# A change to a kernel

A Trainium2 kernel in raw Bass. Each change is traced through the code before it is run; then its result is given, and at the end why.

## The inputs

From the reference program:

~~~python
kernel_name = 'mk_prb_d2_jaxref_r4_8b3d3a'
~~~

The reference program's inputs, by name, type and shape:

~~~text
L0_attn_x: float32 [8, 1024, 256]
L0_attn_Wq: float32 [256, 256]
L0_attn_Wk: float32 [256, 256]
L0_attn_Wv: float32 [256, 256]
L0_attn_Wo: float32 [256, 256]
L0_ffn_W_gate: float32 [256, 8]
L0_ffn_b_gate: float32 [8]
L0_ffn_W1: float32 [8, 256, 256]
L0_ffn_b1: float32 [8, 256]
L0_ffn_W2: float32 [8, 256, 256]
L0_ffn_b2: float32 [8, 256]
L1_attn_Wq: float32 [256, 256]
L1_attn_Wk: float32 [256, 256]
L1_attn_Wv: float32 [256, 256]
L1_attn_Wo: float32 [256, 256]
L1_attn_bo: float32 [256]
L1_ffn_We: float32 [8, 256, 256]
L1_ffn_be: float32 [8, 256]
L1_ffn_Wg: float32 [256, 8]
L1_ffn_bg: float32 [8]
~~~

## The kernel

This version passes the check below. Parts that the changes do not touch are left out, as marked.

~~~python
from contextlib import ExitStack
import concourse.bass as bass
from concourse import mybir
F32 = mybir.dt.float32
BF16 = mybir.dt.bfloat16
I32 = mybir.dt.int32
ALU = mybir.AluOpType
ACT = mybir.ActivationFunctionType
AX_X = mybir.AxisListType.X
P = 128
BANK = 512
NB, T, D = 8, 1024, 256
H, DH = 16, 16
E = 8
GR = 16
EPS = 1e-5
TINY = 1e-12
LOWEST = -3.0e38
LAYERS = 2
NT = T // P
KD = D // P
GH = 4
NG = H // GH
HS = 32
VW = DH + 1
VROW = H * VW + HS - VW
CH = T // BANK
HT = NT // CH
NP = 2 * KD
STACK = 6 * DH
# ... lines 31 to 38 left out
NSETS = CH * NG
# ... lines 40 to 43 left out
def pieces_of(n):
    c = n // NG
    return [(j, t, a, min(a + BANK, (t + 1) * P)) for a in range(0, (c + 1) * BANK, BANK)
            for j in range(GH) for t in range(c * HT, (c + 1) * HT)]
PIECES = [(n, k) for n in range(NSETS) for k in range(len(pieces_of(n)))]
PER_STEP = len(PIECES) // NU
MAX0 = -10
TURN = [MAX0 + (max(i for i, (m, _) in enumerate(PIECES) if m == n) + 1) // PER_STEP for n in range(NSETS)]
assert len(PIECES) == PER_STEP * NU and all(a + 1 < b for a, b in zip(TURN, FIRST))
NTILE = 2 * T // P + E - 1
SLOTS = NTILE * P
# ... lines 55 to 80 stand in the diff
    return q if rest == 0 and 0 <= q < NR else None
def at_step(g, steps):
    keys = steps.items() if isinstance(steps, dict) else enumerate(steps)
    return [(k, run_at(g, d)) for k, d in keys if run_at(g, d) is not None]
def unit(g):
    q, u = divmod(g, NU)
    return (q, u) if 0 <= q < NR else None
# ... lines 88 to 93 left out
def tile_hidden(g):
    tile = tile_turned(g, 1)
    return tile if tile and layer(tile[0]) == 0 else None
def tile_out(g, later=0):
    for stage, of in ((1, 1), (2, 0)):
        tile = tile_turned(g, stage + later)
        if tile and layer(tile[0]) == of:
            return tile
    return None
def set_ended(g):
    return [(q, n) for n, q in at_step(g, [u + 2 for u in LAST])]
# ... lines 105 to 112 left out
DIAG_NO = {u: n for n, u in enumerate(u for u in range(NU) if is_diag(u))}
NDIAG = len(DIAG_NO)
MXRING, STRING = 3, 4
def uses():
    mx, st = {}, {}
    for g in range(BEGIN, NR * NU + END - NU):
        if tile_turned(g):
            st["tokens", *tile_turned(g)] = len(st)
        work = maxima_at(g)
        turns = at_step(g, TURN)
# ... lines 123 to 135 stand in the diff
                    mx["proj", q, c, n] = len(mx)
                for t, q in at_step(g, VALUES):
# ... lines 138 to 147 stand in the diff
        for _, q in at_step(g, [GATE_ROWS]):
            mx["pos", q] = len(mx)
            for c in range(CH):
                mx["gateT", q, c] = len(mx)
    return mx, st
MX, ST = uses()
def attention_moe_kernel(nc, A, out):
    ctx = ExitStack()
    with ctx:
        def sb(name, shape, dt=F32):
            return ctx.enter_context(nc.sbuf_tensor(name, shape, dt))
        def sem(name):
            return ctx.enter_context(nc.semaphore(name))
        wqk = [sb(f"wqk{l}", [P, 2, KD, D]) for l in range(LAYERS)]
        wvg = [sb(f"wvg{l}", [P, KD, D + E]) for l in range(LAYERS)]
        wo = [sb(f"wo{l}", [P, KD, D]) for l in range(LAYERS)]
        wbias = [sb(f"wbias{l}", [P, D]) for l in range(LAYERS)]
        bg = [sb(f"bg{l}", [P, E]) for l in range(LAYERS)]
# ... lines 166 to 169 left out
        ys = sb("ys", [P, YRING, D])
        yk = sb("yk", [P, GRING, D])
        x = sb("x", [P, 2, NT, D])
        xn = sb("xn", [P, NT, D])
        xnT = sb("xnT", [P, KD, T])
        parts = sb("parts", [P, KD, 2, 3, BANK], BF16)
        rest = sb("rest", [P, 2, BANK])
        k_first = sb("k_first", [P, NG, GH, BANK], BF16)
        k_second = sb("k_second", [P, 2, GH, BANK], BF16)
        qs = sb("qs", [P, NG, GH, BANK], BF16)
        v = sb("v", [P, 2, NT, VROW])
        probs = sb("probs", [P, 2, GH, BANK])
# ... lines 182 to 189 stand in the diff
        osum = sb("osum", [P, 2, HT, GH])
        stats = sb("stats", [P, NT, 6])
        mv = sb("mv", [P, NT, 2])
        rstd = sb("rstd", [P, NT])
# ... lines 194 to 200 stand in the diff
        gs = sb("gs", [P, NT, E])
        gtot = sb("gtot", [P, NT])
        ginv = sb("ginv", [P, NT])
        rank = graw
        gate = sb("gate", [P, NT, GR])
        cgt = sb("cgt", [P, NT, E, E])
        cge = sb("cge", [P, NT, E, E])
        earlier = sb("earlier", [P, E, E])
        before = sb("before", [P, P], BF16)
        ones = sb("ones", [P, P], BF16)
        steps = sb("steps", [P, E, NT])
        tile_no = sb("tile_no", [P, NTILE, E])
# ... lines 213 to 217 left out
        base = sb("base", [P, E])
# ... lines 219 to 227 left out
        w_dram = [nc.dram_tensor(f"w_tiles{l}", (E * P, n), F32, kind="Internal").ap()
                  for l, n in enumerate((W_ALL, KD * D))]
        xg_dram = [nc.dram_tensor(f"x_slots{c}", (SLOTS, D), F32, kind="Internal").ap() for c in range(2)]
# ... lines 231 to 236 left out
        w_attn = [sem(f"w_attn{l}") for l in range(LAYERS)]
        wqk_ready = sem("wqk_ready")
        w_packed = [sem(f"w_packed{l}") for l in range(LAYERS)]
        slots_clear = sem("slots_clear")
        cleared = sem("cleared")
        consts = sem("consts")
        x_loaded = [[sem(f"x_loaded{b}{c}") for c in range(CH)] for b in range(2)]
        x_stored = [[sem(f"x_stored{b}{c}") for c in range(CH)] for b in range(2)]
        stat_ready = sem("stat_ready")
        rstd_ready = sem("rstd_ready")
        xn_ready = sem("xn_ready")
        mx_full = sem("mx_full")
        mx_read = sem("mx_read")
# ... lines 250 to 267 left out
        combined = sem("combined")
        msplit_ready = sem("msplit_ready")
        mrow_loaded = sem("mrow_loaded")
        masked = sem("masked")
        probs_used = sem("probs_used")
        o_read = sem("o_read")
# ... lines 274 to 280 stand in the diff
        block = ctx.enter_context(nc.Block())
        PROGRAM = range(BEGIN, NR * NU + END - NU)
        def apart(eng):
            eng.sem_inc(waits_passed, 1)
# ... lines 285 to 293 left out
            def link(ins):
                count[0] += 1
                ins.then_inc(s, 1)
                eng.wait_ge(s, count[0])
# ... lines 298 to 303 left out
        def _(sp):
            def load(dst, src, s):
                sp.dma_start(dst, src).then_inc(s, 16)
            def load_attention(l):
                load(wqk_raw[l][:, 0], A["wk"][l].rearrange("(k p) n -> p k n", p=P), w_attn[l])
                load(wqk_raw[l][:, 1], A["wq"][l].rearrange("(k p) n -> p k n", p=P), w_attn[l])
                load(wvg[l][:], A["wvg"][l].rearrange("(k p) n -> p k n", p=P), w_attn[l])
                load(wo[l][:], A["wo"][l].rearrange("(k p) n -> p k n", p=P), w_attn[l])
                load(wbias[l][:], A["wbias"][l], w_attn[l])
                load(bg[l][:], A["bg"][l].partition_broadcast(P), w_attn[l])
            def x_rows(q, c):
                return x[:, q % 2, c * HT:(c + 1) * HT]
            def load_x(q, c):
                sp.dma_start(x_rows(q, c),
                             A["x"][batch(q)].rearrange("(c t p) d -> c p t d", p=P, c=CH)[c]).then_inc(x_loaded[q % 2][c], 16)
            def store_x(q, c):
                sp.wait_ge(mx_read, mx_done("y", q, 2 * c + 1))
                sp.wait_ge(combined, q * NPICK + (c + 1) * NPICK // CH)
                sp.dma_start(out[batch(q)].rearrange("(c t p) d -> c p t d", p=P, c=CH)[c],
                             x_rows(q, c)).then_inc(x_stored[q % 2][c], 16)
            def store_parts(q, c, tile):
                for m in range(2):
                    sp.wait_ge(parts_ready, parts_no(q, c, 2 * tile + m) + 1)
                    for half_tile in range(2):
                        rows = slice(half_tile * DH * GH, (half_tile + 1) * DH * GH)
                        sp.dma_start(qk_dram[q % 2, c, 2 * tile + half_tile, m].rearrange("a p t -> p a t"),
                                     parts[rows, tile, m]).then_inc(qk_stored[tile], 16)
            def load_stack(q, n, m, buf, s):
                c, g = n // NG, n % NG
                sp.wait_ge(qk_stored[g // 2], (q * CH + c + 1) * 64)
                src = qk_dram[q % 2, c, g, m].rearrange("a (d h) t -> (a d) (h t)", h=GH)
                row = 0
                for a, b in BLOCKS[m]:
                    rows = (b - a) * DH
                    sp.dma_start(buf[row:row + rows].rearrange("p h t -> p (h t)"),
                                 src[a * DH:b * DH]).then_inc(s, 16)
                    row += rows
            def scores_done(q, n):
                if q >= 0:
                    sp.wait_ge(st_read, st_done("unit", q, LAST[n], GH - 1))
# ... lines 344 to 353 left out
            def load_maxima(q, n):
                sp.wait_ge(mx_read, mx_done("turn", q, n))
                for a in range(MROWS):
                    row = qs[STACK + a:STACK + a + 1, n % NG].rearrange("p h (n q) -> p (h n) q", q=P)
                    sp.dma_start(row, mT[a * GH * HT:(a + 1) * GH * HT, :]).then_inc(mrow_loaded, 16)
            def load_tokens(q, t):
                m = tile_no_of(q, t)
                if t == 0:
                    sp.wait_ge(scattered, (q + 1) * NPICK * 16)
                if m >= XRING:
                    sp.wait_ge(st_full, st_done("tokens", *divmod(m - XRING, NTILE)))
                sp.dma_start(xg[:, m % XRING], xg_dram[q % 2][t * P:(t + 1) * P]).then_inc(xg_loaded[m % XRING], 16)
            def load_weights(q, t):
                m = tile_no_of(q, t)
                l = layer(q)
                if t == 0:
                    sp.wait_ge(experts_ready, q + 1)
                    sp.wait_ge(w_packed[l], 16 * (3 if l == 0 else 1) * E)
                if m >= WRING:
                    sp.wait_ge(st_full, st_done("out", *divmod(m - WRING, NTILE)))
                width = W_ALL if l == 0 else KD * D
                e = sp.value_load(expert[0:1, q % 2, t:t + 1], min_val=0, max_val=E - 1)
                sp.dma_start(wt[:, m % WRING, 0:width], w_dram[l][bass.ds(e * P, P)]).then_inc(wt_loaded[m % WRING], 16)
            def store_tile(q, t):
                m = tile_no_of(q, t)
                sp.wait_ge(st_read, st_done("out", q, t))
                sp.dma_start(y_dram[q % 2][t * P:(t + 1) * P], ys[:, m % YRING]).then_inc(y_stored[m % YRING], 16)
            def step(g):
                if tile_out(g, 1):
                    store_tile(*tile_out(g, 1))
                if tile_turned(g, -2):
# ... lines 385 to 391 stand in the diff
                        store_parts(q, c, n // 2)
                for n, q in at_step(g, LOAD_Q):
                    load_q(q, n)
                for n, q in at_step(g, LOAD_K):
                    load_k(q, n)
                for c, q in at_step(g, STORE):
                    if layer(q) == LAYERS - 1:
                        store_x(q, c)
                for c, q in at_step(g, LOAD_X):
                    if q >= 2 and layer(q) == 0:
                        sp.wait_ge(x_stored[q % 2][c], 16 * (batch(q) // 2))
                        load_x(q, c)
            for c in range(CH):
                load_x(0, c)
            load_attention(0)
            for c in range(CH):
# ... lines 408 to 417 stand in the diff
                for b in range(2):
                    sp.wait_ge(x_stored[b][c], 16 * (NB // 2))
        @block.gpsimd
        def _(pool):
            link = own_chain(pool, pool_done)
            def deviations(q, c):
                ts = slice(c * HT, (c + 1) * HT)
                pool.wait_ge(stat_ready, q * CH + c + 1)
                link(pool.tensor_scalar(rstd[:, ts], mv[:, ts, 1], EPS, None, ALU.add))
# ... lines 427 to 433 stand in the diff
                    in_=xn[:, a // 2], in_offset=None).then_inc(scattered, 16)
            def gather(q, a):
                m = q * NPICK + a
# ... lines 437 to 440 left out
                need(pool, combined, m - GRING + 1)
# ... lines 442 to 445 left out
            def causal(q, u):
                pool.wait_ge(st_read, st_done("unit", q, u, GH - 1))
                tri = probs[:, u % 2, :, 0:P]
                pool.affine_select(out=tri, in_=tri, compare_op=ALU.is_ge, fill=0.0, base=0,
                                   pattern=[[0, GH], [1, P]], channel_multiplier=-1).then_inc(masked, 1)
            def low_parts(q, c, n):
                pool.wait_ge(mid_ready, parts_no(q, c, n) + 1)
                m = 2 if n % 2 == 0 else 0
                pool.tensor_tensor(parts[:, n // 2, n % 2, m], rest[:, n % 2], parts[:, n // 2, n % 2, 1],
                                   ALU.subtract).then_inc(parts_ready, 1)
            def step(g):
                for c, q in at_step(g, DEVIATIONS):
                    deviations(q, c)
                if unit(g) and is_diag(unit(g)[1]):
                    causal(*unit(g))
                for (c, n), q in at_step(g - 1, PROJ):
                    low_parts(q, c, n)
                for a, q in at_step(g, SCATTER):
                    scatter(q, a)
# ... lines 465 to 522 stand in the diff
            def exponentials(q, u, j):
                w = unit_cols(u)[1]
                if j == 0:
                    need(act, probs_used, q * NU + u - 1)
                ps = full("unit", q, u, j)
                act.activation(probs[:, u % 2, j, 0:w], ps[:, 0:w], ACT.Exp, scale=DH ** -0.5).then_inc(st_read, 1)
# ... lines 529 to 541 left out
            def take_result(q, t):
# ... lines 543 to 546 left out
                act.activation(ys[:, m % YRING], ps[:, 0:D], ACT.Copy).then_inc(st_read, 1)
            def take_set(q, n):
                act.wait_ge(probs_used, q * NU + LAST[n] + 1)
                if (q, n) != (0, 0):
                    last = divmod(q * NSETS + n - 1, NSETS)
                    act.wait_ge(mx_full, mx_done("set", *last))
                act.activation(oraw[:], po[:], ACT.Copy).then_inc(o_read, 1)
            def take_x(q, c, k):
                ps = full("xT", q, c, k)
                act.activation(xnT[:, k, c * BANK:(c + 1) * BANK], ps[:], ACT.Copy).then_inc(st_read, 1)
# ... lines 557 to 562 left out
            def middle_parts(q, c, n):
                act.wait_ge(mx_read, mx_done("proj", q, c, n))
                act.activation(parts[:, n // 2, n % 2, 1], rest[:, n % 2], ACT.Copy).then_inc(mid_ready, 1)
            def take_values(q, t):
                if q == 0 and t == 0:
                    act.wait_ge(consts, 2)
# ... lines 569 to 575 left out
                act.activation(graw[:, t], ps[:, D:D + E], ACT.Copy).then_inc(st_read, 1)
            def take_output(q, c, k):
# ... lines 578 to 581 left out
                act.activation(attn[:, k], ps[:], ACT.Copy).then_inc(st_read, 1)
            def step(g):
                if tile_turned(g):
                    take_tokens(*tile_turned(g))
                if unit(g):
                    exponentials(*unit(g), 0)
                for q, n in set_ended(g):
                    take_set(q, n)
                if tile_hidden(g):
# ... lines 591 to 596 stand in the diff
                    high_parts(q, c, n)
                for t, q in at_step(g, VALUES):
# ... lines 599 to 606 stand in the diff
                    exponentials(*unit(g), 3)
                for _, q in at_step(g, [GATES + 1]):
                    if layer(q) == 1:
                        act.wait_ge(logits_ready, q // 4 * 2 + q % 2 + 1)
                        act.activation(graw[:], gs[:], ACT.Exp).then_inc(gexp_ready, 1)
# ... lines 612 to 619 stand in the diff
            def full(*key):
                dve.wait_ge(mx_full, MX[key] + 1)
                return pmx[MX[key] % MXRING]
            def statistics(q, c, half_chunk):
                ts = range(c * HT + half_chunk * 2, c * HT + half_chunk * 2 + 2)
                if half_chunk == 0:
# ... lines 626 to 631 stand in the diff
                link(ins)
                for t in ts:
                    ins = dve.bn_aggr(mv[:, t], stats[:, t])
                if half_chunk:
                    ins.then_inc(stat_ready, 1)
            def normalise(q, c, half_chunk):
                if half_chunk == 0:
                    dve.wait_ge(rstd_ready, q * CH + c + 1)
                    if q >= 1 and c == 0:
                        dve.wait_ge(scattered, q * NPICK * 16)
                for t in range(c * HT + half_chunk * 2, c * HT + half_chunk * 2 + 2):
                    dve.tensor_scalar(xn[:, t], x[:, q % 2, t], mv[:, t, 0:1], rstd[:, t:t + 1], ALU.subtract,
                                      ALU.mult).then_inc(xn_ready, 1)
            def maximum(q, n, k):
                j, t, a, b = pieces_of(n)[k]
                col = j * HT + t % HT
                if k == 0 and q * NSETS + n >= 2:
                    dve.wait_ge(msplit_ready, q * NSETS + n - 1)
                src = full("max", q, n, k)[:, 0:b - a]
                if b < (t + 1) * P:
                    dve.tensor_reduce(rmax0[:, col:col + 1], src, AX_X, ALU.max).then_inc(mx_read, 1)
                else:
                    if a:
                        dve.wait_ge(mx_read, mx_done("max", q, n, k - GH * HT))
                    dve.tensor_tensor_reduce(
                        out=src, in0=src, in1=mask[:, BANK - (b - a):BANK], op0=ALU.add,
                        op1=ALU.max, scale=1.0, scalar=rmax0[:, col:col + 1] if a else LOWEST,
                        accum_out=rmax[:, n % 2, col:col + 1]).then_inc(mx_read, 1)
            def gates(q, part):
                l = layer(q)
                tile_e = lambda a: a[:].unsqueeze(2).broadcast_to([P, NT, E])
                value, picked = gs[:], gate[:, :, 0:E]
# ... lines 664 to 669 stand in the diff
                elif part == 1 and l == 1:
                    link(dve.tensor_reduce(gtot[:], value, AX_X, ALU.max))
                elif part == 2 and l == 1:
                    dve.tensor_tensor(value, value, tile_e(gtot), ALU.subtract).then_inc(logits_ready, 1)
# ... lines 674 to 701 left out
                elif part == 13 and l == 1:
                    link(dve.reciprocal(ginv[:], gtot[:]))
                    dve.tensor_tensor(picked, picked, tile_e(ginv), ALU.mult).then_inc(gate_ready, 1)
                elif part == 14:
                    dve.wait_ge(mx_read, mx_done("pos", q))
# ... lines 707 to 740 left out
                elif part == 25:
                    dve.tensor_scalar(expert[:, q % 2, 0:NTILE], tsum[:], -1.0, None, ALU.add).then_inc(experts_ready, 1)
            def attention_output(q, n):
                g, c = n % NG, n // NG
                if n == NG:
                    dve.wait_ge(st_full, st_done("oT", q, 0, KD - 1))
                if n == 0 and q >= 1:
                    dve.wait_ge(st_full, st_done("oT", q - 1, CH - 1, KD - 1))
                src = full("set", q, n)[:].rearrange("p (t h d) -> p t h d", h=GH, d=HS)
                total = osum[:, n % 2]
                link(dve.tensor_scalar(total, src[:, :, :, DH], TINY, None, ALU.max))
                link(dve.reciprocal(total, total))
                dst = otok[:, :, g * GH * DH:(g + 1) * GH * DH]
                dve.tensor_tensor(dst.rearrange("p t (h d) -> p t h d", d=DH), src[:, :, :, 0:DH],
                                  total.unsqueeze(3).broadcast_to([P, HT, GH, DH]),
                                  ALU.mult).then_inc(mx_read, 1)
            def add_attention(q, b):
                if b == 2:
                    dve.wait_ge(combined, (q + 1) * NPICK)
                ps = full("y", q, b)
                rows = x[:, q % 2, 2 * b:2 * b + 2].rearrange("p t d -> p (t d)")
                dve.tensor_tensor(rows, ps[:], rows, ALU.add).then_inc(mx_read, 1)
            def combine(q, a):
                m = q * NPICK + a
                dve.wait_ge(gathered[m % GRING], 16 * (m // GRING + 1))
                if a == 0:
                    dve.wait_ge(mx_read, mx_done("y", q, 1))
                if a % 2:
                    dve.wait_ge(combined, m)
                row = x[:, q % 2, a // 2]
                dve.scalar_tensor_tensor(out=row, in0=yk[:, m % GRING], scalar=gpick[:, q % 2, a:a + 1],
                                         in1=row, op0=ALU.mult, op1=ALU.add).then_inc(combined, 1)
# ... lines 773 to 782 stand in the diff
                dve.tensor_copy(mT[:], ps[:].bitcast(BF16)[0:MROWS * GH * HT, 0:P]).then_inc(mx_read, 1)
            def split_projection(q, c, n):
                p = parts_no(q, c, n)
                dve.wait_ge(hi_ready, p + 1)
                need(dve, parts_ready, p - 1)
                m = 0 if n % 2 == 0 else 2
                dve.tensor_tensor(rest[:, n % 2], pmx[MX["proj", q, c, n] % MXRING][:],
                                  parts[:, n // 2, n % 2, m], ALU.subtract).then_inc(mx_read, 1)
            def take_places(q):
                ps = full("pos", q)
# ... lines 793 to 828 stand in the diff
                dve.wait_ge(w_attn[l], 96)
                for m in range(2):
                    for k in range(KD):
# ... lines 832 to 843 stand in the diff
            pe.wait_ge(consts, 1)
            def mx(*key):
                need(pe, mx_read, MX[key] - MXRING + 1)
                return pmx[MX[key] % MXRING]
            def st(*key):
                need(pe, st_read, ST[key] - STRING + 1)
                return pst[ST[key] % STRING]
            def scores(q, u, j):
# ... lines 852 to 857 stand in the diff
                keys = k_first[:, n % NG] if k < HT else k_second[:, n % 2]
                pe.matmul(ps[:, 0:w], keys[0:SROWS, j, k % HT * P:(k % HT + 1) * P],
                          qs[0:SROWS, n % NG, j, a:a + w], start=True, stop=True).then_inc(st_full, 1)
# ... lines 861 to 868 stand in the diff
                if k == GH * HT:
                    pe.wait_ge(k_second_loaded[n % 2], (2 * q + (n - NG) // 2 + 1) * 48)
                bk = mx("max", q, n, k)
                keys = k_first[:, n % NG] if a == 0 else k_second[:, n % 2]
                pe.matmul(bk[:, 0:b - a], qs[0:STACK, n % NG, j, t % HT * P:(t % HT + 1) * P],
                          keys[0:STACK, j, 0:b - a], start=True, stop=True).then_inc(mx_full, 1)
# ... lines 875 to 881 left out
            def hidden(q, t):
                m = tile_no_of(q, t)
                pe.wait_ge(wt_loaded[m % WRING], 16 * (m // WRING + 1))
                pe.wait_ge(st_read, st_done("tokens", q, t))
                ps = st("hidden", q, t)
                for j in range(KD):
                    for k in range(KD):
                        a = k * D + j * P
                        mm = pe.matmul(ps[:, j * P:(j + 1) * P], wt[:, m % WRING, a:a + P], xgT[:, m % 2, k],
                                       start=(k == 0), stop=(k == KD - 1))
                mm.then_inc(st_full, 1)
            def expert_out(q, t):
                m = tile_no_of(q, t)
                if layer(q) == 0:
                    pe.wait_ge(st_read, st_done("hidden", q, t))
# ... lines 897 to 906 left out
            def attend(q, u):
# ... lines 908 to 912 left out
                else:
                    pe.wait_ge(st_read, st_done("unit", q, u, GH - 1))
# ... lines 915 to 921 left out
            def turn(ps, src, k):
# ... lines 923 to 925 left out
            def turn_maxima(q, n):
                pe.wait_ge(msplit_ready, q * NSETS + n + 1)
                bk = mx("turn", q, n)
                pe.transpose(bk[:].bitcast(BF16)[0:MROWS * GH * HT, 0:P], mparts[:], identb[:]).then_inc(mx_full, 1)
            def turn_set(q, n):
                pe.wait_ge(o_read, q * NSETS + n + 1)
                bk = mx("set", q, n)
                for t in range(HT):
                    mm = pe.transpose(bk[:, t * P:(t + 1) * P], oraw[:, t * P:(t + 1) * P], ident[:])
                mm.then_inc(mx_full, 1)
            def turn_output(q, c):
                pe.wait_ge(mx_read, mx_done("set", q, (c + 1) * NG - 1))
                for k in range(KD):
                    turn(st("oT", q, c, k), otok, k)
            def project_output(q, b):
                c, l = b // 2, layer(q)
                pe.wait_ge(st_read, st_done("oT", q, c, KD - 1))
                pe.wait_ge(mx_read, mx_done("gateT", q, CH - 1))
                ps = mx("y", q, b)
# ... lines 945 to 951 stand in the diff
                                       wo[l][:, k], start=False, stop=(k == KD - 1), skip_group_check=True)
                mm.then_inc(mx_full, 1)
            def find_places(q):
                pe.wait_ge(picks_ready, q + 1)
                ps = mx("pos", q)
                pe.matmul(ps[:, 0:NT * E], before[:], picks[:].rearrange("p t e -> p (t e)"), start=True, stop=False,
# ... lines 958 to 980 left out
            def values(q, t):
                l = layer(q)
                if t == 0:
                    pe.wait_ge(w_attn[l], 96)
                pe.wait_ge(st_read, st_done("xT", q, t // HT, KD - 1))
# ... lines 986 to 990 left out
            def turn_x(q, c, k):
                pe.wait_ge(xn_ready, q * NT + (c + 1) * HT)
                if q >= 1 and c == 0 and k == 0:
                    pe.wait_ge(mx_full, mx_done("proj", q - 1, CH - 1, NP - 1))
                turn(st("xT", q, c, k), xn[:, c * HT:(c + 1) * HT], k)
            def step(g):
                work = maxima_at(g)
                if tile_turned(g):
                    turn_tokens(*tile_turned(g))
# ... lines 1000 to 1012 stand in the diff
                            project(q, c, n)
                        for t, q in at_step(g, VALUES):
# ... lines 1015 to 1026 stand in the diff
                    find_places(q)
                    for c in range(CH):
                        turn_gates(q, c)
            for g in PROGRAM:
                step(g)
def kernel(**inputs):
# ... lines 1033 to 1036 left out
    def biases(expert_bias, out_bias):
        rows = np.zeros((P, D), expert_bias.dtype)
# ... lines 1039 to 1051 left out
    data = {"x": g["L0_attn_x"], "w1": g["L0_ffn_W1"], "w2": g["L0_ffn_W2"], "b1": g["L0_ffn_b1"].reshape(E, KD, P).transpose(2, 0, 1),
            "we": g["L1_ffn_We"]}
    nc = bacc.Bacc("TRN2", target_bir_lowering=False, num_devices=1)
    arrays, A = {}, {}
    def declare(name, a):
        a = np.ascontiguousarray(a)
        arrays[f"in_{name}"] = a
        return nc.dram_tensor(f"in_{name}", a.shape, mybir.dt.from_np(a.dtype), kind="ExternalInput").ap()
    for name, a in data.items():
        A[name] = declare(name, a)
    for name, both in per_layer.items():
        A[name] = [declare(f"{name}{l}", a) for l, a in enumerate(both)]
# ... lines 1064 to 1067 left out
~~~

## The check

Each version is built for the chip and then run in the instruction-level simulator with its race detector on. The run must end, and the outputs must be finite and agree with the reference within bounds. A version can fail by a data race, a semaphore race, a deadlock, NaN or inf, wrong values, a read of memory that it has not written, or a refusal by the build. The simulator fills memory that was never written with NaN and refuses most reads of bytes that still belong to an earlier tile.

## Change 1, to the kernel above

~~~diff
--- before.py
+++ after.py
@@ -55,26 +55,27 @@
 XRING, WRING, YRING, GRING = 2, 3, 2, 8
 W_OUT, W_BIAS, W_ALL = KD * D, 2 * KD * D, 2 * KD * D + KD
 NPICK = 2 * NT
-STATS = {0: (-43, -42), 1: (-39, -38)}
-DEVIATIONS = {0: -41, 1: -37}
-NORMALISE = {0: (-40, -39), 1: (-36, -35)}
-XT = {(0, 0): -38, (0, 1): -37, (1, 0): -34, (1, 1): -33}
-VALUES = (-36, -35, -34, -33, -32, -31, -30, -29)
-GATES = -28
+STATS = {0: (-46, -45), 1: (-40, -39)}
+DEVIATIONS = {0: -44, 1: -38}
+NORMALISE = {0: (-43, -42), 1: (-37, -36)}
+XT = {(0, 0): -41, (0, 1): -40, (1, 0): -35, (1, 1): -34}
+VALUES = (-39, -38, -37, -36, -33, -32, -31, -30)
+GATES = -29
 GATE_PLACES = [0, 2, 3] + list(range(8, 19)) + list(range(24, 36))
 GATE_ROWS = GATES + 5
-SCATTER = tuple(-20 + a // 2 for a in range(NPICK))
-PROJ = {(0, 0): -27, (0, 1): -25, (0, 2): -23, (0, 3): -21, (1, 0): -19, (1, 1): -17, (1, 2): -15, (1, 3): -13}
+SCATTER = tuple(-21 + a // 2 for a in range(NPICK))
+PROJ = {(0, 0): -28, (0, 1): -26, (0, 2): -20, (0, 3): -18, (1, 0): -12, (1, 1): -10, (1, 2): -4, (1, 3): -2}
 LOAD_Q = (-19, -15, -8, 0, 4, 8, 12, 16)
-LOAD_K = (-19, -15, -8, 0, -8, 0, 24, 32)
-TILE0 = -9
+LOAD_K = (-19, -15, -8, 0, -6, 1, 24, 32)
+TILE0 = -11
 GATHER = tuple(38 + a // 2 for a in range(NPICK))
-COMBINE = tuple(a + 2 for a in GATHER)
-OT = (18, 50)
-Y = (20, 22, 51, 52)
-STORE = (48, 53)
-LOAD_X = (-46, -41)
+COMBINE = tuple(a + 3 for a in GATHER)
+OT = (17, 49)
+Y = (21, 29, 50, 51)
+STORE = (46, 52)
+LOAD_X = (-48, -42)
 END = max(STORE) + 1
+PACK0, ATTENTION1, ORDER, PACK1 = -40, 1, (-35, 10), 4
 BEGIN = min(STATS[0])
 def run_at(g, d):
     q, rest = divmod(g - d, NU)
@@ -123,13 +124,7 @@
         for j in range(GH):
             for q, n, k in work[j:j + 1]:
                 mx["max", q, n, k] = len(mx)
-            if unit(g):
-                st["unit", *unit(g), j] = len(st)
-            if j == 0 and tile_hidden(g):
-                st["hidden", *tile_hidden(g)] = len(st)
-            if j == 1:
-                for n, q in turns:
-                    mx["turn", q, n] = len(mx)
+            if j == 2:
                 for (c, k), q in at_step(g, XT):
                     st["xT", q, c, k] = len(st)
                 for (c, n), q in at_step(g, PROJ):
@@ -138,10 +133,17 @@
                     st["v", q, t] = len(st)
                 for b, q in at_step(g, Y):
                     mx["y", q, b] = len(mx)
-            if j == 2 and tile_out(g):
+            if j == 3 and tile_out(g):
                 st["out", *tile_out(g)] = len(st)
-        for q, n in set_ended(g):
-            mx["set", q, n] = len(mx)
+            if unit(g):
+                st["unit", *unit(g), j] = len(st)
+            if j == 0 and tile_hidden(g):
+                st["hidden", *tile_hidden(g)] = len(st)
+            if j == 2:
+                for q, n in set_ended(g):
+                    mx["set", q, n] = len(mx)
+        for n, q in turns:
+            mx["turn", q, n] = len(mx)
         for c, q in at_step(g, OT):
             for k in range(KD):
                 st["oT", q, c, k] = len(st)
@@ -182,8 +184,8 @@
         oraw = sb("oraw", [P, BANK])
         otok = sb("otok", [P, HT, D])
         attn = sb("attn", [P, KD, BANK])
-        wqk_raw = [m[:].rearrange("p a b -> p (a b)").rearrange("p (m k n) -> p m k n", m=2, k=KD) for m in (attn, otok)]
-        gateT = sb("gateT", [P, 2, T])
+        wqk_raw = [m[:].rearrange("p a b -> p (a b)").rearrange("p (m k n) -> p m k n", m=2, k=KD) for m in (otok, attn)]
+        gateT = sb("gateT", [GR, 2, T])
         mask = sb("mask", [P, BANK], BF16)
         ident = sb("ident", [P, P])
         identb = sb("identb", [P, P], BF16)
@@ -194,7 +196,7 @@
         half = sb("half", [P, NT])
         rmax = sb("rmax", [P, 2, GH * HT])
         rmax0 = sb("rmax0", [P, GH * HT])
-        mrest = sb("mrest", [P, GH * HT])
+        scratch = sb("scratch", [P, 1])
         mparts = sb("mparts", [P, MROWS * GH * HT], BF16)
         mT = sb("mT", [MROWS * GH * HT, P], BF16)
         graw = sb("graw", [P, NT, E])
@@ -274,7 +276,6 @@
         hi_ready = sem("hi_ready")
         mid_ready = sem("mid_ready")
         waits_passed = sem("waits_passed")
-        mask_clear = sem("mask_clear")
         k_ones = sem("k_ones")
         dve_done = sem("dve_done")
         pool_done = sem("pool_done")
@@ -385,7 +386,7 @@
                     load_tokens(*tile_turned(g, -2))
                 if tile_turned(g, -1):
                     load_weights(*tile_turned(g, -1))
-                for n, q in at_step(g, TURN):
+                for n, q in at_step(g - 1, TURN):
                     load_maxima(q, n)
                 for (c, n), q in at_step(g - 2, PROJ):
                     if n % 2:
@@ -408,10 +409,8 @@
                 load_x(1, c)
             sp.wait_ge(cleared, 1)
             for c in range(2):
-                for a, b in ((0, NTILE // 2), (NTILE // 2, NTILE)):
-                    sp.dma_start(xg_dram[c].rearrange("(p r) d -> p r d", p=P)[:, a:b],
-                                 probs[:].rearrange("p a h t -> p (a h t)")[:, 0:(b - a) * D].rearrange(
-                                     "p (r d) -> p r d", d=D)).then_inc(slots_clear, 16)
+                sp.dma_start(xg_dram[c].rearrange("(p r) d -> p r d", p=P),
+                             ys[:, 0].unsqueeze(1).broadcast_to([P, NTILE, D])).then_inc(slots_clear, 16)
             for g in PROGRAM:
                 step(g)
             for c in range(CH):
@@ -427,7 +426,7 @@
                 pool.tensor_tensor(rstd[:, ts], rstd[:, ts], half[:, 0:HT], ALU.pow).then_inc(rstd_ready, 1)
             def scatter(q, a):
                 if a == 0:
-                    pool.wait_ge(slots_clear, 2 * 2 * 16)
+                    pool.wait_ge(slots_clear, 2 * 16)
                     pool.wait_ge(slots_ready, q + 1)
                 pool.indirect_dma_start(
                     out=xg_dram[q % 2], out_offset=bass.IndirectOffsetOnAxis(ap=slot[:, q % 2, a:a + 1], axis=0),
@@ -465,58 +464,60 @@
                 for a, q in at_step(g, GATHER):
                     gather(q, a)
             pool.memset(half[:], -0.5)
-            pool.memset(mask[:], 0.0).then_inc(mask_clear, 1)
+            pool.memset(ys[:, 0], 0.0).then_inc(cleared, 1)
             for m in (ident, identb):
                 link(pool.memset(m[:], 0.0))
             link(pool.affine_select(out=ident[:], in_=ident[:], compare_op=ALU.not_equal, fill=1.0, base=0,
                                     pattern=[[-1, P]], channel_multiplier=1))
             pool.affine_select(out=identb[:], in_=identb[:], compare_op=ALU.not_equal, fill=1.0, base=0,
                                pattern=[[-1, P]], channel_multiplier=1).then_inc(consts, 1)
-            pool.memset(probs[:], 0.0).then_inc(cleared, 1)
-            for m in (v, gateT, gate, earlier, before):
+            for b in range(2):
+                pool.memset(v[:, b, :, H * VW:VROW], 0.0)
+                sums_col = v[:, b, :, 0:H * VW].rearrange("p t (h d) -> p t h d", d=VW)[:, :, :, DH:VW]
+                pool.memset(sums_col, 1.0)
+            for m in (mask, gate, earlier, before):
                 link(pool.memset(m[:], 0.0))
-            pool.wait_ge(mask_clear, 1)
             tri = mask[:, BANK - P:BANK]
-            link(pool.affine_select(out=tri, in_=tri, compare_op=ALU.is_ge, fill=LOWEST, base=0,
-                                    pattern=[[-1, P]], channel_multiplier=1))
-            link(pool.affine_select(out=earlier[:], in_=earlier[:], compare_op=ALU.is_ge, fill=1.0, base=0,
-                                    pattern=[[-1, E], [1, E]], channel_multiplier=0))
-            link(pool.affine_select(out=before[:], in_=before[:], compare_op=ALU.is_ge, fill=1.0, base=0,
-                                    pattern=[[-1, P]], channel_multiplier=1))
-            link(pool.memset(ones[:], 1.0))
-            link(pool.iota(steps[:], pattern=[[0, E], [P, NT]], base=0, channel_multiplier=0,
-                           allow_small_or_imprecise_dtypes=True))
-            link(pool.iota(tile_no[:], pattern=[[1, NTILE], [0, E]], base=0, channel_multiplier=0,
-                           allow_small_or_imprecise_dtypes=True))
-            for b in range(2):
-                sums_col = v[:, b, :, 0:H * VW].rearrange("p t (h d) -> p t h d", d=VW)[:, :, :, DH:VW]
-                link(pool.memset(sums_col, 1.0))
-            pool.memset(gate[:, :, E:E + 1], 1.0).then_inc(consts, 1)
+            pool.affine_select(out=tri, in_=tri, compare_op=ALU.is_ge, fill=LOWEST, base=0,
+                               pattern=[[-1, P]], channel_multiplier=1)
+            pool.affine_select(out=earlier[:], in_=earlier[:], compare_op=ALU.is_ge, fill=1.0, base=0,
+                               pattern=[[-1, E], [1, E]], channel_multiplier=0)
+            pool.affine_select(out=before[:], in_=before[:], compare_op=ALU.is_ge, fill=1.0, base=0,
+                               pattern=[[-1, P]], channel_multiplier=1)
+            pool.memset(ones[:], 1.0)
+            pool.iota(steps[:], pattern=[[0, E], [P, NT]], base=0, channel_multiplier=0,
+                      allow_small_or_imprecise_dtypes=True)
+            pool.iota(tile_no[:], pattern=[[1, NTILE], [0, E]], base=0, channel_multiplier=0,
+                      allow_small_or_imprecise_dtypes=True)
+            link(pool.memset(gate[:, :, E:E + 1], 1.0))
+            pool.sem_inc(consts, 1)
             for g in PROGRAM:
                 step(g)
+                if g == DEVIATIONS[1]:
+                    pool.wait_ge(rstd_ready, CH)
+                    link(pool.memset(k_first[STACK:P], 1.0))
+                    pool.memset(k_second[STACK:P], 1.0).then_inc(k_ones, 1)
+                    pool.wait_ge(k_ones, 1)
         @block.scalar
         def _(act):
-            act.wait_ge(consts, 1)
             load = lambda dst, src, s: act.dma_start(dst, src).then_inc(s, 16)
-            def load_experts(l):
-                for e in range(E):
-                    rows = slice(e * P, (e + 1) * P)
-                    if l == 0:
-                        for m, w in enumerate((A["w1"], A["w2"])):
-                            load(w_dram[0][rows, m * W_OUT:(m + 1) * W_OUT].rearrange("p (k n) -> p k n", k=KD),
-                                 w[e].rearrange("(k p) n -> p k n", p=P), w_packed[0])
-                        load(w_dram[0][rows, W_BIAS:W_ALL], A["b1"][:, e], w_packed[0])
-                    else:
-                        load(w_dram[1][rows].rearrange("p (k n) -> p k n", k=KD),
-                             A["we"][e].rearrange("(k p) n -> p k n", p=P), w_packed[1])
-            load_experts(0)
-            load(wqk_raw[1][:, 0], A["wk"][1].rearrange("(k p) n -> p k n", p=P), w_attn[1])
-            load(wqk_raw[1][:, 1], A["wq"][1].rearrange("(k p) n -> p k n", p=P), w_attn[1])
-            load(wvg[1][:], A["wvg"][1].rearrange("(k p) n -> p k n", p=P), w_attn[1])
-            load(wo[1][:], A["wo"][1].rearrange("(k p) n -> p k n", p=P), w_attn[1])
-            load(wbias[1][:], A["wbias"][1], w_attn[1])
-            load(bg[1][:], A["bg"][1].partition_broadcast(P), w_attn[1])
-            load_experts(1)
+            def pack_expert(l, e):
+                rows = slice(e * P, (e + 1) * P)
+                if l == 0:
+                    for m, w in enumerate((A["w1"], A["w2"])):
+                        load(w_dram[0][rows, m * W_OUT:(m + 1) * W_OUT].rearrange("p (k n) -> p k n", k=KD),
+                             w[e].rearrange("(k p) n -> p k n", p=P), w_packed[0])
+                    load(w_dram[0][rows, W_BIAS:W_ALL], A["b1"][:, e], w_packed[0])
+                else:
+                    load(w_dram[1][rows].rearrange("p (k n) -> p k n", k=KD),
+                         A["we"][e].rearrange("(k p) n -> p k n", p=P), w_packed[1])
+            def load_attention():
+                load(wqk_raw[1][:, 0], A["wk"][1].rearrange("(k p) n -> p k n", p=P), w_attn[1])
+                load(wqk_raw[1][:, 1], A["wq"][1].rearrange("(k p) n -> p k n", p=P), w_attn[1])
+                load(wvg[1][:], A["wvg"][1].rearrange("(k p) n -> p k n", p=P), w_attn[1])
+                load(wo[1][:], A["wo"][1].rearrange("(k p) n -> p k n", p=P), w_attn[1])
+                load(wbias[1][:], A["wbias"][1], w_attn[1])
+                load(bg[1][:], A["bg"][1].partition_broadcast(P), w_attn[1])
             def full(*key):
                 act.wait_ge(st_full, ST[key] + 1)
                 return pst[ST[key] % STRING]
@@ -591,6 +592,8 @@
                     take_hidden(*tile_hidden(g))
                 if unit(g):
                     exponentials(*unit(g), 1)
+                for (c, n), q in at_step(g - 1, PROJ):
+                    middle_parts(q, c, n)
                 for (c, k), q in at_step(g, XT):
                     take_x(q, c, k)
                 for (c, n), q in at_step(g, PROJ):
@@ -599,8 +602,6 @@
                     take_values(q, t)
                 if unit(g):
                     exponentials(*unit(g), 2)
-                for (c, n), q in at_step(g - 1, PROJ):
-                    middle_parts(q, c, n)
                 if tile_out(g):
                     take_result(*tile_out(g))
                 if unit(g):
@@ -612,8 +613,16 @@
                 for c, q in at_step(g, OT):
                     for k in range(KD):
                         take_output(q, c, k)
+            act.wait_ge(consts, 1)
+            act.activation(scratch[:], half[:, 0:1], ACT.Exp)
             for g in PROGRAM:
                 step(g)
+                if 0 <= g - PACK0 < E:
+                    pack_expert(0, g - PACK0)
+                if g == ATTENTION1:
+                    load_attention()
+                if 0 <= g - PACK1 < E:
+                    pack_expert(1, g - PACK1)
         @block.vector
         def _(dve):
             link = own_chain(dve, dve_done)
@@ -626,6 +635,8 @@
                     if layer(q) == 0:
                         dve.wait_ge(x_loaded[q % 2][c], 16 * (batch(q) // 2 + 1))
                     elif c == 0:
+                        dve.wait_ge(combined, (q - 2) * NPICK + NPICK // CH)
+                    else:
                         dve.wait_ge(mx_read, mx_done("y", q - 2, 2 * CH - 1))
                 for t in ts:
                     ins = dve.bn_stats(stats[:, t], x[:, q % 2, t])
@@ -664,6 +675,8 @@
                 other = value.unsqueeze(2).broadcast_to([P, NT, E, E])
                 own = value.unsqueeze(3).broadcast_to([P, NT, E, E])
                 if part == 0:
+                    if q == 0:
+                        dve.wait_ge(consts, 2)
                     dve.wait_ge(st_read, st_done("v", q, NT - 1))
                     dve.wait_ge(w_attn[l], 96)
                     link(dve.tensor_tensor(value, graw[:], bg[l][:].unsqueeze(1).broadcast_to([P, NT, E]), ALU.add))
@@ -773,10 +786,9 @@
             def split_maxima(q, n):
                 dve.wait_ge(mx_read, mx_done("max", q, n, len(pieces_of(n)) - 1))
                 m = GH * HT
-                link(dve.tensor_scalar(mrest[:], rmax[:, n % 2], -1.0, None, ALU.mult))
-                link(dve.tensor_copy(mparts[:, 0:m], mrest[:]))
-                link(dve.tensor_tensor(mrest[:], mrest[:], mparts[:, 0:m], ALU.subtract))
-                dve.tensor_copy(mparts[:, m:2 * m], mrest[:]).then_inc(msplit_ready, 1)
+                link(dve.tensor_scalar(mparts[:, 0:m], rmax[:, n % 2], -1.0, None, ALU.mult))
+                dve.scalar_tensor_tensor(out=mparts[:, m:2 * m], in0=rmax[:, n % 2], scalar=-1.0, in1=mparts[:, 0:m],
+                                         op0=ALU.mult, op1=ALU.subtract).then_inc(msplit_ready, 1)
             def turn_maxima(q, n):
                 ps = full("turn", q, n)
                 need(dve, mrow_loaded, (q * NSETS + n) * 32)
@@ -793,36 +805,35 @@
                 dve.tensor_copy(place[:].rearrange("p t e -> p (t e)"), ps[:, 0:(NT + 1) * E]).then_inc(mx_read, 1)
                 for c in range(CH):
                     ps = full("gateT", q, c)
-                    dve.tensor_copy(gateT[0:GR, q % 2, c * BANK:(c + 1) * BANK], ps[0:GR, :]).then_inc(mx_read, 1)
+                    dve.tensor_copy(gateT[:, q % 2, c * BANK:(c + 1) * BANK], ps[0:GR, :]).then_inc(mx_read, 1)
             def step(g):
                 work = maxima_at(g)
-                turns = at_step(g, TURN)
-                for n, q in turns:
+                for n, q in at_step(g, TURN):
                     split_maxima(q, n)
                 for m in range(4):
                     for piece in work[m:m + 1]:
                         maximum(*piece)
                     if m == 1:
-                        for n, q in turns:
-                            turn_maxima(q, n)
                         for c in range(CH):
                             for a, q in at_step(g, STATS[c]):
                                 statistics(q, c, a)
                             for a, q in at_step(g, NORMALISE[c]):
                                 normalise(q, c, a)
-                        for (c, n), q in at_step(g, PROJ):
-                            split_projection(q, c, n)
-                        for b, q in at_step(g, Y):
-                            add_attention(q, b)
+                        for a, q in at_step(g, COMBINE):
+                            combine(q, a)
                     for part, place_at in enumerate(GATE_PLACES):
                         for q in [run_at(g, GATES + place_at // 4)]:
                             if q is not None and place_at % 4 == m:
                                 gates(q, part)
                     if m == 2:
-                        for a, q in at_step(g, COMBINE):
-                            combine(q, a)
-                for q, n in set_ended(g):
-                    attention_output(q, n)
+                        for (c, n), q in at_step(g, PROJ):
+                            split_projection(q, c, n)
+                        for b, q in at_step(g, Y):
+                            add_attention(q, b)
+                        for q, n in set_ended(g):
+                            attention_output(q, n)
+                for n, q in at_step(g, TURN):
+                    turn_maxima(q, n)
                 for _, q in at_step(g, [GATE_ROWS]):
                     take_places(q)
             def order_weights(l):
@@ -832,12 +843,9 @@
                         ins = dve.tensor_copy(wqk[l][:, m, k].rearrange("p (g d h) -> p g d h", d=DH, h=GH),
                                               wqk_raw[l][:, m, k].rearrange("p (g h d) -> p g d h", d=DH, h=GH))
                 ins.then_inc(wqk_ready, 1)
-            dve.memset(k_first[STACK:P], 1.0)
-            dve.memset(k_second[STACK:P], 1.0).then_inc(k_ones, 1)
-            dve.wait_ge(consts, 2)
             for g in PROGRAM:
-                if g in (STATS[1][1], 0):
-                    order_weights(0 if g else 1)
+                if g in ORDER:
+                    order_weights(ORDER.index(g))
                 step(g)
         @block.tensor
         def _(pe):
@@ -852,6 +860,8 @@
                 n, k = UNITS[u]
                 a, w = unit_cols(u)
                 a %= BANK
+                if (q, u, j) == (0, 0, 0):
+                    pe.wait_ge(k_ones, 1)
                 if j == 0 and k == 0:
                     pe.wait_ge(mrow_loaded, (q * NSETS + n + 1) * 32)
                 ps = st("unit", q, u, j)
@@ -861,8 +871,6 @@
             def maxima(q, n, k):
                 j, t, a, b = pieces_of(n)[k]
                 if k == 0:
-                    if q == 0 and n == 0:
-                        pe.wait_ge(k_ones, 1)
                     pe.wait_ge(q_loaded[n % NG], (q * CH + n // NG + 1) * 48)
                     if n < NG:
                         pe.wait_ge(k_first_loaded[n], (q + 1) * 48)
@@ -945,7 +953,7 @@
                 for t in range(2):
                     tile = 2 * b + t
                     local = tile - c * HT
-                    pe.matmul(ps[:, t * D:(t + 1) * D], gateT[:, q % 2, tile * P:(tile + 1) * P], wbias[l][:],
+                    pe.matmul(ps[:, t * D:(t + 1) * D], gateT[:, q % 2, tile * P:(tile + 1) * P], wbias[l][0:GR],
                               start=(t == 0), stop=False, skip_group_check=True)
                     for k in range(KD):
                         mm = pe.matmul(ps[:, t * D:(t + 1) * D], attn[:, k, local * P:(local + 1) * P],
@@ -1000,13 +1008,7 @@
                 for j in range(GH):
                     for piece in work[j:j + 1]:
                         maxima(*piece)
-                    if unit(g):
-                        scores(*unit(g), j)
-                    if j == 0 and tile_hidden(g):
-                        hidden(*tile_hidden(g))
-                    if j == 1:
-                        for n, q in at_step(g, TURN):
-                            turn_maxima(q, n)
+                    if j == 2:
                         for (c, k), q in at_step(g, XT):
                             turn_x(q, c, k)
                         for (c, n), q in at_step(g, PROJ):
@@ -1015,12 +1017,19 @@
                             values(q, t)
                         for b, q in at_step(g, Y):
                             project_output(q, b)
-                    if j == 2 and tile_out(g):
+                    if j == 3 and tile_out(g):
                         expert_out(*tile_out(g))
+                    if unit(g):
+                        scores(*unit(g), j)
+                    if j == 0 and tile_hidden(g):
+                        hidden(*tile_hidden(g))
+                    if j == 2:
+                        for q, n in set_ended(g):
+                            turn_set(q, n)
+                for n, q in at_step(g, TURN):
+                    turn_maxima(q, n)
                 if unit(g - 1):
                     attend(*unit(g - 1))
-                for q, n in set_ended(g):
-                    turn_set(q, n)
                 for c, q in at_step(g, OT):
                     turn_output(q, c)
                 for _, q in at_step(g, [GATE_ROWS]):
~~~

### Trace

1. The diff, hunk by hunk:
 - The schedule constants move, and `PACK0`, `ATTENTION1`, `ORDER`, `PACK1` are new.
 - `uses()` reorders `MX` and `ST`: `xT`, `proj`, `v`, `y` at j=2 before the unit, `out` at j=3, `set` at j=2, `turn` at the step's end.
 - `wqk_raw` swaps `attn` and `otok`. `gateT` shrinks to 16 partitions. `mrest` goes, and `scratch` comes.
 - `mask_clear` goes. `load_maxima` runs one step later. The slot clear reads `ys[:, 0]`, with `slots_clear` at 32.
 - Pool setup has fewer links and partial `v` memsets, and it takes over the ones rows of the keys.
 - Activation spreads its weight DMAs over steps, warms Exp and moves `middle_parts`.
 - Vector has new waits in statistics and gates, a shorter `split_maxima` and a new step order. PE moves the `k_ones` wait, uses 16-row bias matmuls and reorders its step.

2. Ring order. With 16 units for chunk 0 and 32 for chunk 1, NU=48, and 192 pieces give 4 per step. TURN is -6,-2,2,6,14,22,30,38.
 PE issues max j, then at j=2 `xT, proj, v, y`, the unit, `set`; after the loop `turn`, `oT`, `pos`, `gateT`. `uses()` numbers them in that order.
 Vector reads max m, at m=2 `proj`, `y`, `set`, then max 3, `turn`, places. This equals the `MX` order, so the `mx_read` counts name the right key.
 Activation reads tokens, unit 0, hidden, unit 1, `xT`, `v`, unit 2, out, unit 3, `oT`, which is the `ST` order.

3. Can the three-bank `mx` ring lock at j=2? PE `set` needs reads up to three entries back. These are the max, proj and y reads that Vector performs before `attention_output`.
 `split_projection` waits on `hi_ready`. Activation reaches `high_parts` after unit 1 and `xT`, both issued by PE earlier. `middle_parts` waits on the split of step g-1. Pool's low parts for the preceding projection are at least one step old. No cycle appears.

4. Front of a run. Stats 0 at -46,-45, deviations -44, normalise -43,-42, `xT` -41,-40, values -39..-36. Chunk 1: -40,-39, then -38, -37,-36, then -35,-34, then -33..-30.
 GATES at -29 waits for `v` tile 7 from -30. The last gate place is 35, so step -21, and SCATTER starts there as before relative to GATES. It ends at -14, and tokens are fetched at -13.
 `xnT` chunk 0 is rewritten at -41, which is step 7 of the previous run; its last projection is at -2. The `turn_x` wait holds that.

5. Keys. Projections store at -24,-16,-8,0. `LOAD_K` for n=0..3 at -19,-15,-8,0 needs the stores of -24 and -16. n=4 at -6 needs -8, and n=5 at 1 needs -8. n=6 at 24 and n=7 at 32 need the store of 0.
 Previous readers of `k_second[0]` end at unit 39, so 42 is late enough; `k_second[1]` ends at 47, before 49. Maxima for n=6 need the second half at step 26, after the load at 24. Queries for n=6 load at 12, after 0.

6. Maxima rows. Vector finishes `turn` at the end of step TURN, and the sync queue loads it at TURN+1. The tightest are n=4 to n=7, such as n=7: 38, load 39, scores 40. `PE` waits on `mrow_loaded`, and the sync queue at 39 waits for no later PE step.
 `split_maxima` writes bf16(-r), then -r minus that; the link sits between, and the values are unchanged.

7. Residual `x`. COMBINE runs 41..48, Y at 21,29,50,51. Layer-1 stats for chunk 0 run at 50 of run q-2, waiting `combined >= (q-2)*16+8`. That is a=0..7, tiles 0..3, and a=0 itself waited on y 1. Chunk 1 waits for y 3, whose y 2 waited for all 16 combines.
 STORE 46 needs combine 7 (step 44), and STORE 52 needs y 3. Reloads at -48 and -42 follow stores at -50 and -44 in the new run's frame.
 Gather a=8 at 42 needs `combined` to have passed a=0, which runs at 41.

8. Does the swap of raw weights race? Layer 0 raw is in `otok`, read by Vector at -35 and overwritten by Vector at step 5.
 Layer 1 raw goes to `attn` by Activation's DMA at g=1; Vector waits `w_attn[1] >= 96` (six DMAs) at g=10. `take_output` overwrites `attn` at 17. It follows `st_full` of `oT`, whose transpose waits on `mx_read` for set 3, which Vector increments at step 17, after the reordering. The chain closes it.
 OT at 17 equals LAST[3]+2, and `set` precedes `oT` in that step.

9. Slot clear. `ys[:, 0]` is zeroed, `cleared` rises, and two DMAs broadcast it over 23 rows per partition. The Trainium skill's DMA page lets a source repeat. The counts are 2*16=32, matched by the scatter. The first `take_result` into `ys[:, 0]` comes after scatter, token load and matmul, hence after both clears.

10. Who writes bytes formerly memset? `v` has 272 head columns: 16 data columns per head from `take_values`, the sums column at 1.0, and the pad 272..286 at 0. The body of `take_values` is left out. `probs` is written 0:w and masked over its first 128 columns on the diagonal; `attend` is left out, so its width is not judged.
 `gateT` rows 0..15 are fully written, and `wbias[0:16]` pairs with them; gate columns past E are zeroed by the gate memset. The 16-row and 128-row matmuls run on one queue into one group, with only the first `start`.

11. Pool setup. The unlinked `affine_select`s follow linked memsets of their buffers. `consts` 2 rises after the linked last memset. The GPSIMD page warns that consecutive instructions are no barrier between cores, but each core takes instructions in turn, so completion of the last on all eight covers the earlier ones. The `sem_inc` itself follows a completion wait.
 Vector's first use of `gate` and `earlier` waits for 2 in gates part 0, and `mask` is read at -10. Exp warming reads `half` after consts 1, issued earlier on the same cores.

12. Ones rows. At g=-38 `rstd_ready` reaches 2 from Pool's own two deviations. The memsets touch partitions 96..127, while loads touch 0..95. Maxima read 0:96 only, and the first scores wait on `k_ones`. No reader is early.

13. Expert packs: -40..-33 give 8*3*16=384 for layer 0, and 4..11 give 128 for layer 1, both as the sync queue waits. Space does not grow materially.

14. Weighing: no fault is found in the printed lines. The riskiest access is the new raw load into `attn`, closed by `dve.wait_ge(w_attn[l], 96)` and the set-3 wait in `turn_output`. What remains open is the width `attend` reads from the no longer cleared `probs`. The forecast is a pass.

Verdict before the run: it passes the check (chance of passing: 80 in 100).

### Result

The version passed the check. It also gave the right result on a Trainium2 chip.

## Why change 1 passed

A near version failed with a data race:

~~~text
RaceCondition: Serialization hazard (Pool instruction with Q7 core 6 writing SBUF partitions 96-111 then Pool instruction with Q7 core 0 writing SBUF partitions 96-111): the earlier instruction is Pool instruction #30 and engine Pool is only synchronized with Pool instructions through #29 when the current instruction issues; two Q7 cores both reading, or both writing, the same 16 SBUF partitions at the same time can corrupt data and hang the Pool engine (seen on trn2 hardware). Make the Pool engine wait for the earlier instruction's completion before it issues the current one.
Earlier instruction:
[cut]
~~~

From that version to this one:

~~~diff
--- before.py
+++ after.py
@@ -185,5 +185,5 @@
         otok = sb("otok", [P, HT, D])
         attn = sb("attn", [P, KD, BANK])
-        wqk_raw = [m[:].rearrange("p a b -> p (a b)").rearrange("p (m k n) -> p m k n", m=2, k=KD) for m in (attn, otok)]
+        wqk_raw = [m[:].rearrange("p a b -> p (a b)").rearrange("p (m k n) -> p m k n", m=2, k=KD) for m in (otok, attn)]
         gateT = sb("gateT", [GR, 2, T])
         mask = sb("mask", [P, BANK], BF16)
@@ -495,6 +495,8 @@
                 step(g)
                 if g == DEVIATIONS[1]:
-                    pool.memset(k_first[STACK:P], 1.0)
+                    pool.wait_ge(rstd_ready, CH)
+                    link(pool.memset(k_first[STACK:P], 1.0))
                     pool.memset(k_second[STACK:P], 1.0).then_inc(k_ones, 1)
+                    pool.wait_ge(k_ones, 1)
         @block.scalar
         def _(act):
~~~

The weak point is the pair of memsets inserted at `g == DEVIATIONS[1]`. `k_first[STACK:P]` starts at partition 96. A Pool instruction counts its Q7 cores from the start partition of the operand, so core 0 writes 96-111, while a full-width Pool instruction gives those partitions to core 6.

The preceding `step(g)` runs `deviations(0, 1)`. Its last instruction, the `ALU.pow` into `rstd`, increments `rstd_ready` and has no Pool wait in the near version. The message matches: core 6 writes 96-111, then core 0 does, with Pool synchronised only through #29. That #30 is the `pow` is likely; the message as printed does not name it.

`pool.wait_ge(rstd_ready, CH)` closes this. CH is 2, and the increments come at -44 and -38. `pool.wait_ge(k_ones, 1)` guards the opposite change, from start 96 back to a later full-width instruction. The `link` orders the two memsets, which share a start and a core map; no run shows it to be needed.

The rule comes from the message: two Q7 cores must not read or write the same 16 partitions together. The skill's GPSIMD page says that consecutive Pool instructions are no barrier between cores.

The trace in hindsight. The outcome was reached without closing the risk that the near version shows. Step 12 comes closest: it recounts `rstd_ready` to 2 at -38 and the partitions 96..127. It then asks only about readers of the ones rows, not about which core writes 96-111 before and after. Step 11 cites the no-barrier warning, but applies it only to the setup, whose operands start at partition 0.

Step 14 puts the risk at the load into `attn`. The widths that steps 10 and 14 leave open in `attend` stood on left-out lines; the passing result settles them for the simulator, and the chip result was right too. The token fetch at -13 in step 4 also rests on left-out lines.

To carry over. When Pool instructions with a nonzero start partition are inserted among full-width ones, map the Q7 cores from each operand's start and look for a completion wait on both sides wherever different cores touch the same 16 partitions.
